# A change to a kernel

A Trainium2 kernel in raw Bass for eight cores. Each change is traced through the code before it is run; then its result is given, and at the end why.

## The inputs

The reference program's inputs, by name, type and shape, before any split over the cores:

~~~text
L0_attn_hidden_states: float32 [4, 256, 512]
L0_attn_q_codes: int32 [512, 4096]
L0_attn_q_scales: float32 [4, 4096]
L0_attn_k_codes: int32 [512, 1024]
L0_attn_k_scales: float32 [4, 1024]
L0_attn_v_codes: int32 [512, 1024]
L0_attn_v_scales: float32 [4, 1024]
L0_attn_o_codes: int32 [4096, 512]
L0_attn_o_scales: float32 [32, 512]
L0_ffn_W_gate: float16 [1792, 512]
L0_ffn_W_up: float16 [1792, 512]
L0_ffn_W_down: float16 [512, 1792]
~~~

## The kernel

This version passes the check below. Parts that the changes do not touch are left out, as marked.

~~~python
from contextlib import ExitStack
import concourse.bass as bass
from concourse import mybir
F32 = mybir.dt.float32
F32R = mybir.dt.float32r
F16 = mybir.dt.float16
I32 = mybir.dt.int32
ALU = mybir.AluOpType
ACT = mybir.ActivationFunctionType
CORES = 8
P = 128
BATCH, SEQ, HID = 4, 256, 512
OWN = BATCH * SEQ // CORES
EARLY = OWN // 2
TILES = SEQ // P
KT = HID // P
NH, NKV = 32, 8
HPG = NH // NKV
GROUPS = NKV
UNITS = 2 + HPG
ROWS = TILES + HPG
ADDED = KT - 1
PAIRS = HPG // 2
PW = P + SEQ
BLOCKS = [slice(0, P), slice(P, PW)]
LAST = GROUPS - 1
SCALED = [(g, 2) for g in range(LAST - 1)] + [(LAST - 1, 0), (LAST - 1, 1), (LAST - 1, 2), (LAST, 1)]
SUMMED = len(SCALED) - 1
VECTOR_HEADS = [(g, h) for g in range(LAST - 2) for h in (0, 1, 3)] + [
    (LAST - 2, 0), (LAST - 2, 3), (LAST - 2, 1), (LAST - 1, 3), (LAST, 0), (LAST, 2), (LAST, 3)]
VECTOR_NORMALISED = [0, LAST - 1, LAST]
TINY = 1e-30
M_DONE = 8
FFN = 1792
MT = FFN // P
CHUNK_TILES = [range(m, m + 2) for m in range(0, MT - 2, 2)] + [range(m, m + 1) for m in (MT - 2, MT - 1)]
CHUNKS = len(CHUNK_TILES)
CHW = 2 * OWN
HALF = HID // 2
DOWN_LOADS = [[slice(2 * c, 2 * c + 2) for c in part] for part in (range(4), range(4, 7))]
DOWN_LAG = 1
SCALE = P ** -0.5
EPS = 1e-5
CLOCK_START, CLOCK_FIRST, CLOCK_NORM, CLOCK_HALVES = 6, 4, 6, 1
OFFSET = -8.0
MASKED = 3.0e38
HIGHEST = 3.4e38
RING = 2
CODES = 3
V_RING = 3
K_BANK = [0, 1]
Q_BANK = [3, 4, 3, 2]
V_BANK = 2
OUT_BANK = [2, 0, 1, 4]
DRAIN_OUT_BANK = [[4, 0, 1, 4], [4, 0, 1, 2], [4, 0, 1]]
LAST_SCORE_BANK = [3, 2]
ROPE_COLS = [slice(0, 4 * P), slice(4 * P, 6 * P)]
ROPE_LAST = [1, 3]
def f(ap):
    return ap.bitcast(F32)
def layer_kernel(nc, x, x_own, kc, vc, vs, qc, us, oc, os_, vs_all, wg, wu, wd, rope_k, rope_q, causal, eye, out):
    with ExitStack() as whole:
        def sem(name):
            return whole.enter_context(nc.semaphore(name))
        def sb(name, shape, dt):
            return whole.enter_context(nc.sbuf_tensor(name, shape, dt))
        def tiles3(ap):
            return ap.rearrange("p (k c) -> p k c", k=KT)
        def ring(name, n, shape, dt):
            return [sb(f"{name}{i}", shape, dt) for i in range(n)]
        ps_u = [whole.enter_context(nc.psum_tensor(f"ps_u{i}", [P, 512], F32)) for i in range(5)]
        ps_s = [whole.enter_context(nc.psum_tensor(f"ps_s{i}", [P, 512], F32)) for i in range(2)]
        ps_pv = whole.enter_context(nc.psum_tensor("ps_pv", [P, 512], F32))
        xn2_banks = [ps_s[0], ps_u[4]]
        y_banks = [ps_pv, ps_s[1]]
        sum_banks = [*ps_s, ps_u[2], ps_u[3]]
        ident = sb("ident", [P, P], F32)
        cos_sb = sb("cos_sb", [P, ROWS * P], F32)
        sin_sb = sb("sin_sb", [P, ROWS * P], F32)
        rope_q_sb = sb("rope_q_sb", [P, 2, OWN], F32)
        mask = sb("mask", [P, PW], F32)
        unit_scale = sb("unit_scale", [P, GROUPS, 1 + HPG, KT], F32)
        out_scale = sb("out_scale", [P, KT, NH], F32)
        out_scale_m = sb("out_scale_m", [P, KT, NH], F32)
        v_scale_all = sb("v_scale_all", [P, NKV * P * KT // P], F32)
        v_most = sb("v_most", [P, 1], F32)
# ... lines 87 to 90 left out
        most = sb("most", [P, 1], F32)
        most_some = sb("most_some", [P, 1], F32)
        most_inv = sb("most_inv", [P, 1], F32)
        x_all = sb("x_all", [P, TILES, HID], F32)
        xn_32 = sb("xn_32", [P, KT, SEQ], F32)
        xn_hi = sb("xn_hi", [P, KT, SEQ], F16)
        xn_lo = sb("xn_lo", [P, KT, SEQ], F16)
        bn = sb("bn", [P, TILES + 1, 6], F32)
        mv = sb("mv", [P, TILES + 1, 2], F32)
        ln = sb("ln", [P, 6, TILES + 1], F32)
        k_codes = ring("k_codes", CODES, [P, KT, P], I32)
        v_codes = ring("v_codes", CODES, [P, KT * P], I32)
        v_scale = ring("v_scale", CODES, [P, KT * P], F32)
        q_codes = sb("q_codes", [P, CODES, HPG, KT, P], I32)
        o_codes = ring("o_codes", RING, [P, HPG, HID], I32)
        wk = ring("wk", RING, [P, KT, P], F16)
        wq = ring("wq", RING, [P, HPG, KT, P], F16)
        wv = ring("wv", RING, [P, KT, P], F32)
        wo = ring("wo", RING, [P, HPG, HID], F16)
        raw = ring("raw", RING, [P, ROWS * P], F32)
        swapped = ring("swapped", RING, [P, ROWS * P], F32)
        roped = ring("roped", RING, [P, ROWS * P], F32)
        v_sb = ring("v_sb", V_RING, [P, TILES, P], F32)
        prob = ring("prob", RING, [P, PAIRS, PW], F32)
        least = sb("least", [P, RING, PAIRS, 2], F32)
        rsum = sb("rsum", [P, RING, PAIRS, 2], F32)
        rinv = sb("rinv", [P, RING, PAIRS, 2], F32)
        prob_t = ring("prob_t", RING, [P, PAIRS, PW], F32)
        heads_hi = ring("heads_hi", RING, [P, PAIRS, TILES, 2, EARLY], F16)
        heads_lo = ring("heads_lo", RING, [P, PAIRS, TILES, 2, EARLY], F16)
        out_t = sb("out_t", [P, KT, OWN], F32)
        out_t_pool = sb("out_t_pool", [P, KT * OWN], F32)
        x_res = x_all[:, 0, :]
        out_scaled = [tiles3(x_all[:, 1, :]), sb("out_scaled1", [P, KT, OWN], F32)]
        gate_16 = q_codes[:].rearrange("p r h k d -> p (r h k d)").bitcast(F16)[:, 0:MT * KT * P].rearrange(
            "p (m k c) -> p m k c", m=MT, k=KT)
        up_16 = sb("up_16", [P, MT, KT, P], F16)
        down_16 = sb("down_16", [P, MT, HID], F16)
        down_32 = sb("down_32", [P, MT, HID], F32R)
        xn2_hi, xn2_lo = xn_hi[:, :, 0:OWN], xn_lo[:, :, 0:OWN]
        h_hi = ring("h_hi", 2, [P, CHW], F32R)
        h_lo = ring("h_lo", 2, [P, CHW], F32R)
        row_bufs = [swapped[t][:, 0:HID] for t in range(TILES)]
        x2, row2, y_sb = x_res, raw[0][:, 0:HID], raw[1][:, 0:HID]
        silu_bufs = [swapped[i][:, 0:CHW] for i in range(2)]
        hidden_bufs = [roped[i][:, 0:CHW] for i in range(2)]
        last_scaled = tiles3(raw[(LAST - 1) % RING][:, 0:HID])
        eps_sb = sb("eps_sb", [P, 1], F32)
        table_probe = sb("table_probe", [P, 4], F32)
        d_x = [sem(f"d_x{t}") for t in range(TILES)]
        d_own, d_id, d_mask, d_us = sem("d_own"), sem("d_id"), sem("d_mask"), sem("d_us")
        d_tab, d_tab_q, tab_q = sem("d_tab"), sem("d_tab_q"), sem("tab_q")
        d_k, d_v = ([sem(f"d_{n}{i}") for i in range(CODES)] for n in "kv")
        d_q = [[sem(f"d_q{i}_{j}") for j in range(PAIRS)] for i in range(CODES)]
        d_o = [sem(f"d_o{i}") for i in range(RING)]
        d_swap = [[sem(f"d_swap{i}_{p}") for p in range(2)] for i in range(RING)]
        d_os, d_vs = sem("d_os"), sem("d_vs")
        d_gate, d_up, d_down, d_out = sem("d_gate"), sem("d_up"), sem("d_down"), sem("d_out")
        ln_bn, ln_mv, ln_chain, ln_row, ln_t = sem("ln_bn"), sem("ln_mv"), sem("ln_chain"), sem("ln_row"), sem("ln_t")
        ln_root, eps_set = sem("ln_root"), sem("eps_set")
        ln_32, ln_hi, ln_lo = sem("ln_32"), sem("ln_hi"), sem("ln_lo")
        k_cast, q_cast, wv_prod, o_cast, o_cast_last, o_cast_v, down_cast = (
            sem(n) for n in ("k_cast", "q_cast", "wv_prod", "o_cast", "o_cast_last", "o_cast_v", "down_cast"))
        m_chain, m_ones, m_mm = sem("m_chain"), sem("m_ones"), sem("m_mm")
        u_mm, u_first, u_acc, v_mm, v_out = sem("u_mm"), sem("u_first"), sem("u_acc"), sem("v_mm"), sem("v_out")
        r_cos, r_sin, r_out = sem("r_cos"), sem("r_sin"), sem("r_out")
        s_mm, s_least, s_exp, s_inv, s_nrm, s_nrm_v = (
            sem(n) for n in ("s_mm", "s_least", "s_exp", "s_inv", "s_nrm", "s_nrm_v"))
        t_mm, t_copy, pv_mm, pv_hi, pv_lo = sem("t_mm"), sem("t_copy"), sem("pv_mm"), sem("pv_hi"), sem("pv_lo")
        o_mm, o_zero, o_acc, o_scaled, o_sum, o_t = (
            sem(n) for n in ("o_mm", "o_zero", "o_acc", "o_scaled", "o_sum", "o_t"))
        f_x2, f_gate, f_up, f_silu, f_h, f_hi, f_lo, f_down, f_y_mm, f_y = (
            sem(n) for n in ("f_x2", "f_gate", "f_up", "f_silu", "f_h", "f_hi", "f_lo", "f_down", "f_y_mm", "f_y"))
        def loaded(g, dmas, slots=CODES):
            return 16 * dmas * (g // slots + 1)
        def of_unit(g, u):
            return UNITS * g + u + 1
        def of_first(g, h=None):
            return (1 + HPG) * g + (1 if h is None else h + 2)
        def of_k(g, k):
            return (1 + HPG) * ADDED * g + k
        def of_q(g, h, k=ADDED):
            return of_k(g, ADDED) + 2 * ADDED * (h // 2) + 2 * (k - 1) + h % 2 + 1
        def of_head(g, h):
            return HPG * g + h + 1
        def of_pair(g, j):
            return 2 * g + j + 1
        def of_block(g, j, b):
            return 2 * PAIRS * g + 2 * j + b + 1
        def of_out(g, h, c=KT - 1):
            return KT * VECTOR_HEADS.index((g, h)) + c + 1
        def out_bank(g, h):
            if (g, h) == (LAST, HPG - 1):
                return ps_pv
            return ps_u[(OUT_BANK if active(g + 3) else DRAIN_OUT_BANK[g - LAST + 2])[h]]
        def score_bank(g, j):
            return ps_s[j] if g < GROUPS - 1 else ps_u[LAST_SCORE_BANK[j]]
        def ucols(u):
            return slice(u * P, (u + 1) * P)
        def of_head_rows(row, h):
            pairs = row[:, TILES * P:].rearrange("p (j t s c) -> p j t s c", j=PAIRS, t=TILES, s=2)
            return pairs[:, h // 2, :, h % 2, :]
        def k_term(k):
            return ps_u[K_BANK[k // 2]][:, (k % 2) * SEQ:(k % 2 + 1) * SEQ]
        def kcols(k):
            return slice(k * P, (k + 1) * P)
        def halves_of(ap):
            return ap.rearrange("p (t c) -> p t c", t=TILES)
        def active(g):
            return 0 <= g < GROUPS
        with nc.Block() as block:
            @block.sync
            def _(sp):
                def load_k(g):
                    n = g % CODES
                    if g >= CODES:
                        sp.wait_ge(k_cast, g - CODES + 1)
                    sp.dma_start(k_codes[n][:], kc[g]).then_inc(d_k[n], 16)
                def load_v(g):
                    n = g % CODES
                    if g >= CODES:
                        sp.wait_ge(wv_prod, g - CODES + 1)
                    sp.dma_start(v_codes[n][:], vc[g]).then_inc(d_v[n], 16)
                    sp.dma_start(v_scale[n][:], vs[g].partition_broadcast(P)).then_inc(d_v[n], 16)
                def load_q(g, j):
                    n, pair = g % CODES, slice(2 * j, 2 * j + 2)
                    if g >= CODES:
                        sp.wait_ge(q_cast, of_pair(g - CODES, j))
                    sp.dma_start(q_codes[:, n, pair], qc[g][:, pair]).then_inc(d_q[n][j], 16)
                def load_o(g):
                    n = g % RING
                    if g >= RING:
                        sp.wait_ge(o_cast, of_pair(g - RING, PAIRS - 1))
                    sp.dma_start(o_codes[n][:], oc[g]).then_inc(d_o[n], 16)
                def load_down(part):
                    for c in DOWN_LOADS[part]:
                        sp.dma_start(down_16[:, c], wd[:, c]).then_inc(d_down, 16)
                def swap_halves(g, p):
                    n, c = g % RING, ROPE_COLS[p]
                    sp.wait_ge(u_acc, of_q(g, ROPE_LAST[p]))
                    if g >= RING:
                        sp.wait_ge(r_out, of_pair(g - RING, p))
                    sp.dma_start(swapped[n][0:64, c], raw[n][64:128, c]).then_inc(d_swap[n][p], 16)
                    sp.dma_start(swapped[n][64:128, c], raw[n][0:64, c]).then_inc(d_swap[n][p], 16)
                for t in range(TILES):
                    sp.dma_start(x_all[:, t, :], x[t]).then_inc(d_x[t], 16)
                sp.dma_start(ident[:], eye).then_inc(d_id, 16)
                sp.dma_start(v_scale_all[:], vs_all).then_inc(d_vs, 16)
                sp.dma_start(unit_scale[:], us).then_inc(d_us, 16)
                load_k(0)
                load_q(0, 0)
                load_q(0, 1)
                load_v(0)
                sp.dma_start(rope_q_sb[:], rope_q).then_inc(d_tab_q, 16)
                for n, table in enumerate((cos_sb, sin_sb)):
                    sp.dma_start(table[:, 0:SEQ], rope_k[n]).then_inc(d_tab, 16)
                load_k(1)
                sp.dma_start(out_scale[:], os_).then_inc(d_os, 16)
                load_q(1, 0)
                load_q(1, 1)
                load_k(2)
                sp.dma_start(mask[:], causal).then_inc(d_mask, 16)
                for i in range(GROUPS):
                    swap_halves(i, 0)
                    if active(i + 1):
# ... lines 256 to 274 left out
                sp.dma_start(x_res, x_own).then_inc(d_own, 16)
                sp.wait_ge(q_cast, of_pair(GROUPS - 1, PAIRS - 1))
                sp.dma_start(gate_16, wg).then_inc(d_gate, 16)
                sp.dma_start(up_16[:], wu).then_inc(d_up, 16)
                for i in range(2):
                    half = slice(i * HALF, (i + 1) * HALF)
                    sp.wait_ge(f_y, i + 1)
                    sp.dma_start(out[:, half], y_sb[:, half]).then_inc(d_out, 16)
                sp.wait_ge(d_out, 32)
            @block.scalar
            def _(act):
                def copy(out, in_):
                    return act.activation(out, in_, ACT.Copy)
                def tables_of_queries():
                    act.wait_ge(d_tab_q, 16)
                    for n, table in enumerate((cos_sb, sin_sb)):
                        one = halves_of(rope_q_sb[:, n]).unsqueeze(2).broadcast_to([P, TILES, 2, EARLY])
                        for j in range(PAIRS):
                            pair = table[:, (TILES + 2 * j) * P:(TILES + 2 * j + 2) * P]
                            copy(pair.rearrange("p (t s c) -> p t s c", t=TILES, s=2), one).then_inc(tab_q, 1)
                def cast_q(g, j):
                    pair = slice(2 * j, 2 * j + 2)
                    act.wait_ge(d_q[g % CODES][j], loaded(g, 1))
                    if g == 1:
                        act.wait_ge(q_cast, PAIRS)
                    if g >= RING:
                        act.wait_ge(u_mm, of_unit(g - RING, 2 + 2 * j + 1))
                    act.activation(wq[g % RING][:, pair], q_codes[:, g % CODES, pair], ACT.Copy, bias=OFFSET).then_inc(q_cast, 1)
                def cast_o(g, j):
                    n, pair = g % RING, slice(2 * j, 2 * j + 2)
                    if j == 0:
                        act.wait_ge(d_o[n], loaded(g, 1, RING))
                    if g >= RING:
                        act.wait_ge(o_mm, of_head(g - RING, 2 * j + 1))
                    act.activation(wo[n][:, pair], o_codes[n][:, pair], ACT.Copy, bias=OFFSET).then_inc(o_cast, 1)
                def raw_free(g, p):
                    if g >= RING:
                        act.wait_ge(d_swap[g % RING][p], loaded(g - RING, 2, RING))
                        act.wait_ge(r_cos, of_pair(g - RING, p))
                def first_k(g):
                    if g == 0:
                        act.wait_ge(d_us, 16)
                    act.wait_ge(u_mm, of_unit(g, 0))
                    raw_free(g, 0)
                    act.activation(raw[g % RING][:, 0:SEQ], k_term(0), ACT.Copy, scale=unit_scale[:, g, 0, 0:1]).then_inc(u_first, 1)
                def first_q(g, h):
                    act.wait_ge(u_mm, of_unit(g, 2 + h))
                    raw_free(g, h // 2)
                    act.activation(of_head_rows(raw[g % RING], h), halves_of(ps_u[Q_BANK[h]][:, kcols(0)]), ACT.Copy,
                                   scale=unit_scale[:, g, 1 + h, 0:1]).then_inc(u_first, 1)
                def v_to_sbuf(g):
                    act.wait_ge(v_mm, g + 1)
                    if g >= V_RING:
                        act.wait_ge(pv_mm, g - V_RING + 1)
                    copy(v_sb[g % V_RING][:].rearrange("p t d -> p (t d)"), ps_u[V_BANK][:, 0:TILES * P]).then_inc(v_out, 1)
                def exps(g, j):
                    n = g % RING
                    act.wait_ge(s_least, of_block(g, j, 1))
                    for b in range(2):
                        p = prob[n][:, j, BLOCKS[b]]
                        act.activation(p, p, ACT.Exp, bias=least[:, n, j, b:b + 1], scale=-1.0,
                                       accum_out=rsum[:, n, j, b:b + 1]).then_inc(s_exp, 1)
                def prob_t_to_sbuf(g, j):
                    act.wait_ge(t_mm, of_pair(g, j))
                    if g >= RING:
                        act.wait_ge(pv_mm, g - RING + 1)
                    copy(prob_t[g % RING][:, j, :], ps_s[j][:, 0:PW]).then_inc(t_copy, 1)
                def heads_to_sbuf(g):
                    act.wait_ge(pv_mm, g + 1)
                    if g == 0:
                        act.wait_ge(m_chain, M_DONE)
                    if g >= RING:
                        act.wait_ge(o_mm, of_head(g - RING, HPG - 1))
                    act.activation(heads_hi[g % RING][:].rearrange("p j t s c -> p (j t s c)"), ps_pv[:], ACT.Copy,
                                   scale=most_inv[:]).then_inc(pv_hi, 1)
                def scale_output(n):
                    g, h = SCALED[n]
                    to = out_scaled[n % RING] if n < SUMMED else last_scaled
                    act.wait_ge(o_mm, of_head(g, h))
                    if RING <= n < SUMMED:
                        act.wait_ge(o_sum, n - RING + 1)
                    for c in range(KT):
                        act.activation(to[:, c, :], out_bank(g, h)[:, kcols(c)], ACT.Copy,
                                       scale=out_scale_m[:, c, HPG * g + h:HPG * g + h + 1]).then_inc(o_scaled, 1)
                def normed_hi(t):
                    act.wait_ge(ln_t, t + 1)
                    copy(xn_hi[:, :, ucols(t)], tiles3(ps_s[t][:])).then_inc(ln_hi, 1)
                def root(first, tiles):
                    act.wait_ge(ln_mv, first + tiles)
                    own = slice(first, first + tiles)
                    act.activation(ln[:, 0, own], mv[:, own, 1], ACT.Sqrt, bias=eps_sb[:]).then_inc(ln_root, 1)
                act.wait_ge(eps_set, 1)
                act.activation(table_probe[:, 0:1], eps_sb[:], ACT.Sqrt)
                root(0, TILES)
                act.activation(table_probe[:, 1:2], eps_sb[:], ACT.Exp)
                for t in range(TILES):
                    normed_hi(t)
                for t in range(TILES):
                    act.wait_ge(ln_lo, t + 1)
                    copy(xn_32[:, :, ucols(t)], tiles3(ps_s[t][:])).then_inc(ln_32, 1)
                first_k(0)
                for i in range(GROUPS):
                    g, b, s, o = i, i - 1, i - 2, i - 3
                    first_q(g, 0)
                    first_q(g, 1)
                    if i == 0:
                        tables_of_queries()
                    if i == 2:
                        cast_q(g, 1)
                    if active(o):
                        cast_o(o, 1)
                    if active(s):
                        prob_t_to_sbuf(s, 0)
                    if active(g + 1) and i > 2:
                        cast_q(g + 1, 0)
                    if active(s):
                        prob_t_to_sbuf(s, 1)
                    if s == 0:
                        cast_q(g + 1, 0)
                        heads_to_sbuf(s)
# ... lines 395 to 431 left out
                for i in range(2):
                    act.wait_ge(ln_t, TILES + i + 1)
                    copy(xn2_hi[:, 2 * i:2 * i + 2], halves_of(xn2_banks[i][:, 0:HALF])).then_inc(ln_hi, 1)
                for c, tiles in enumerate(CHUNK_TILES):
                    cols = slice(0, len(tiles) * OWN)
                    act.wait_ge(f_gate, c + 1)
                    if c >= 2:
                        act.wait_ge(f_h, c - 1)
                    act.activation(silu_bufs[c % 2][:, cols], ps_u[c % 2][:, cols], ACT.Silu).then_inc(f_silu, 1)
                    act.wait_ge(f_h, c + 1)
                    if c >= 2:
                        act.wait_ge(f_down, c - 1)
                    copy(h_hi[c % 2][:, cols], hidden_bufs[c % 2][:, cols]).then_inc(f_hi, 1)
            @block.vector
            def _(dve):
# ... lines 447 to 461 left out
                def statistics(first, rows):
                    for t, row in enumerate(rows, first):
                        if first == 0:
                            dve.wait_ge(d_x[t], 16)
                        dve.bn_stats(bn[:, t, :], row).then_inc(ln_bn, 1)
                    for t in range(first, first + len(rows)):
                        dve.wait_ge(ln_bn, t + 1)
                        dve.bn_aggr(mv[:, t, :], bn[:, t, :]).then_inc(ln_mv, 1)
                def normalise(t, rows, to):
                    dve.tensor_scalar(to, rows, mv[:, t, 0:1], ln[:, 5, t:t + 1], ALU.subtract, ALU.mult).then_inc(ln_row, 1)
                def product(out, codes, scale):
                    return dve.scalar_tensor_tensor(out=out, in0=codes, scalar=OFFSET, in1=scale, op0=ALU.add, op1=ALU.mult)
                def v_weights(g):
                    n = g % CODES
                    dve.wait_ge(d_v[n], loaded(g, 2))
                    if g >= RING:
                        dve.wait_ge(v_mm, g - RING + 1)
                    product(wv[g % RING][:].rearrange("p k d -> p (k d)"), v_codes[n][:], v_scale[n][:]).then_inc(wv_prod, 1)
                def add_output(g, h):
                    dve.wait_ge(o_mm, of_head(g, h))
                    for c in range(KT):
                        if g == 0 and h == 0:
                            dve.wait_ge(o_zero, 2)
                        else:
                            dve.wait_ge(o_acc, of_out(g, h, c) - KT)
                        dve.scalar_tensor_tensor(
                            out=out_t[:, c, :], in0=out_bank(g, h)[:, kcols(c)],
                            scalar=out_scale_m[:, c, HPG * g + h:HPG * g + h + 1], in1=out_t[:, c, :],
                            op0=ALU.mult, op1=ALU.add).then_inc(o_acc, 1)
                def cast_last_o():
                    n, pair = LAST % RING, slice(2, 4)
                    dve.wait_ge(d_o[n], loaded(LAST, 1, RING))
                    dve.wait_ge(o_mm, of_head(LAST - RING, 3))
                    dve.tensor_scalar(wo[n][:, pair], o_codes[n][:, pair], OFFSET, None, ALU.add).then_inc(o_cast_v, 1)
                def heads_rest(g):
                    n = g % RING
                    dve.wait_ge(pv_hi, g + 1)
                    hi, lo = (b[n][:].rearrange("p j t s c -> p (j t s c)") for b in (heads_hi, heads_lo))
                    dve.scalar_tensor_tensor(out=lo, in0=ps_pv[:], scalar=most_inv[:], in1=hi,
                                             op0=ALU.mult, op1=ALU.subtract).then_inc(pv_lo, 1)
                def largest_v_scale():
                    dve.wait_ge(d_vs, 16)
                    dve.tensor_reduce(v_most[:], v_scale_all[:], op=ALU.max, axis=mybir.AxisListType.X).then_inc(m_chain, 1)
                    dve.tensor_reduce(v_least[:], v_scale_all[:], op=ALU.min, axis=mybir.AxisListType.X).then_inc(m_chain, 1)
                    dve.wait_ge(m_chain, 2)
                    dve.scalar_tensor_tensor(out=v_size[:], in0=v_least[:], scalar=-1.0, in1=v_most[:],
                                             op0=ALU.mult, op1=ALU.max).then_inc(m_chain, 1)
                    dve.wait_ge(m_chain, 3)
                    dve.tensor_scalar(v_diag[:], ident[:], v_size[:], None, ALU.mult).then_inc(m_chain, 1)
                def largest_v_scale_inverse():
                    dve.wait_ge(m_mm, 1)
                    dve.tensor_reduce(most[:], ps_pv[:, 0:P], op=ALU.max, axis=mybir.AxisListType.X).then_inc(m_chain, 1)
                    dve.wait_ge(m_chain, 5)
                    dve.tensor_scalar(most_some[:], most[:], TINY, None, ALU.max).then_inc(m_chain, 1)
                    dve.wait_ge(m_chain, 6)
                    dve.reciprocal(most_inv[:], most_some[:]).then_inc(m_chain, 1)
                    dve.wait_ge(d_os, 16)
                    dve.tensor_scalar(out_scale_m[:], out_scale[:], most_some[:], None, ALU.mult).then_inc(m_chain, 1)
                    dve.wait_ge(m_chain, M_DONE)
                def other_term_k(g, k):
                    row = raw[g % RING][:, 0:SEQ]
                    if k == 1:
                        dve.wait_ge(u_first, of_first(g))
                    else:
                        dve.wait_ge(u_mm, of_unit(g, 1))
                        dve.wait_ge(u_acc, of_k(g, k - 1))
                    dve.scalar_tensor_tensor(out=row, in0=k_term(k), scalar=unit_scale[:, g, 0, k:k + 1], in1=row,
                                             op0=ALU.mult, op1=ALU.add).then_inc(u_acc, 1)
                def other_terms_q(g, j):
                    for k in range(1, KT):
                        for h in (2 * j, 2 * j + 1):
                            if k == 1:
                                dve.wait_ge(u_first, of_first(g, h))
                            else:
                                dve.wait_ge(u_acc, of_q(g, h, k - 1))
                            row = of_head_rows(raw[g % RING], h)
                            dve.scalar_tensor_tensor(
                                out=row, in0=halves_of(ps_u[Q_BANK[h]][:, kcols(k)]), scalar=unit_scale[:, g, 1 + h, k:k + 1],
                                in1=row, op0=ALU.mult, op1=ALU.add).then_inc(u_acc, 1)
                def maxima(g, j):
                    n = g % RING
                    if g == 0:
                        dve.wait_ge(d_mask, 16)
                    if g >= RING:
                        dve.wait_ge(t_mm, of_pair(g - RING, j))
                    dve.wait_ge(s_mm, of_pair(g, j))
                    for b, cols in enumerate(BLOCKS):
                        dve.tensor_tensor_reduce(
                            out=prob[n][:, j, cols], in0=score_bank(g, j)[:, cols], in1=mask[:, cols],
                            scale=1.0, scalar=HIGHEST, op0=ALU.add, op1=ALU.min,
                            accum_out=least[:, n, j, b:b + 1]).then_inc(s_least, 1)
                def inverse_sums(g):
                    n = g % RING
                    dve.wait_ge(s_exp, of_block(g, PAIRS - 1, 1))
                    dve.reciprocal(rinv[:, n], rsum[:, n]).then_inc(s_inv, 1)
                def normalise_probs(g):
                    n = g % RING
                    dve.wait_ge(s_inv, g + 1)
                    for j in range(PAIRS):
                        for b, cols in enumerate(BLOCKS):
                            dve.tensor_scalar(prob[n][:, j, cols], prob[n][:, j, cols], rinv[:, n, j, b:b + 1], None,
                                              ALU.mult).then_inc(s_nrm_v, 1)
# ... lines 564 to 655 left out
            def _(pool):
                def cast_k(g):
                    pool.wait_ge(d_k[g % CODES], loaded(g, 1))
                    if g >= RING:
                        pool.wait_ge(u_mm, of_unit(g - RING, 1))
                    pool.tensor_scalar(wk[g % RING][:], k_codes[g % CODES][:], OFFSET, 1.0, ALU.add, ALU.mult).then_inc(k_cast, 1)
                def rope_cos_part(g, p):
                    n, c = g % RING, ROPE_COLS[p]
                    pool.wait_ge(u_acc, of_q(g, ROPE_LAST[p]))
                    if g >= RING:
                        pool.wait_ge(s_mm, of_pair(g - RING, 1))
                    pool.tensor_tensor(roped[n][:, c], raw[n][:, c], cos_sb[:, c], ALU.mult).then_inc(r_cos, 1)
                def rope_sin_part(g, p):
                    n, c = g % RING, ROPE_COLS[p]
                    pool.wait_ge(d_swap[n][p], loaded(g, 2, RING))
                    pool.tensor_tensor(swapped[n][:, c], swapped[n][:, c], sin_sb[:, c], ALU.mult).then_inc(r_sin, 1)
                    pool.wait_ge(r_cos, of_pair(g, p))
                    pool.wait_ge(r_sin, of_pair(g, p))
                    pool.tensor_tensor(roped[n][:, c], roped[n][:, c], swapped[n][:, c], ALU.add).then_inc(r_out, 1)
                def normalise_probs(g):
                    n = g % RING
                    pool.wait_ge(s_inv, g + 1)
                    for j in range(PAIRS):
                        for b, cols in enumerate(BLOCKS):
                            pool.tensor_scalar(prob[n][:, j, cols], prob[n][:, j, cols], rinv[:, n, j, b:b + 1], 1.0,
                                               ALU.mult, ALU.mult).then_inc(s_nrm, 1)
                def sum_output(n):
                    pool.wait_ge(o_scaled, KT * (n + 1))
                    if n:
                        pool.wait_ge(o_sum, n)
                    pool.tensor_tensor(out_t_pool[:], out_t_pool[:], out_scaled[n % RING][:].rearrange("p c t -> p (c t)"),
                                       ALU.add).then_inc(o_sum, 1)
                def cast_first_q(j):
                    pair = slice(2 * j, 2 * j + 2)
                    pool.wait_ge(d_q[0][j], loaded(0, 1))
                    pool.tensor_scalar(wq[0][:, pair], q_codes[:, 0, pair], OFFSET, 1.0, ALU.add, ALU.mult).then_inc(q_cast, 1)
                def cast_last_o(g, j):
                    n, pair = g % RING, slice(2 * j, 2 * j + 2)
                    pool.wait_ge(d_o[n], loaded(g, 1, RING))
                    pool.wait_ge(o_mm, of_head(g - RING, 2 * j + 1))
                    pool.tensor_scalar(wo[n][:, pair], o_codes[n][:, pair], OFFSET, 1.0, ALU.add, ALU.mult).then_inc(o_cast_last, 1)
                def cast_down(m):
                    pool.tensor_scalar(down_32[:, m, :], down_16[:, m, :], 1.0, 1.0, ALU.mult, ALU.mult).then_inc(down_cast, 1)
# ... lines 699 to 732 left out
            def _(pe):
                def outputs_read(g, h):
                    if active(g):
                        if (g, h) in SCALED:
                            pe.wait_ge(o_scaled, KT * (SCALED.index((g, h)) + 1))
                        else:
                            pe.wait_ge(o_acc, of_out(g, h))
                def k_unit(g, u):
                    if g == 0:
                        pe.wait_ge(ln_lo, TILES)
                    pe.wait_ge(k_cast, g + 1)
                    if g:
                        pe.wait_ge(u_acc, of_k(g - 1, 2 * u + 1))
                    outputs_read(g - 4, 1 + u)
                    for k in (2 * u, 2 * u + 1):
                        for part in (xn_hi, xn_lo):
                            mm = pe.matmul(k_term(k), wk[g % RING][:, k, :], part[:, k, :], start=part is xn_hi, stop=part is xn_lo)
                    mm.then_inc(u_mm, 1)
                def q_unit(g, h):
                    pe.wait_ge(q_cast, of_pair(g, h // 2))
                    if h == 0 and g:
                        pe.wait_ge(u_acc, of_q(g - 1, 2))
                    if h == 1:
                        if g:
                            pe.wait_ge(u_acc, of_q(g - 1, 1))
                        outputs_read(g - 4, 3)
                    if h == 2:
                        pe.wait_ge(u_acc, of_q(g, 0))
                    if h == 3:
                        if g:
                            pe.wait_ge(v_out, g)
                        outputs_read(g - 3, 0)
                    for k in range(KT):
                        for part in (xn_hi, xn_lo):
                            mm = pe.matmul(halves_of(ps_u[Q_BANK[h]][:, kcols(k)]), wq[g % RING][:, h, k, :],
                                           halves_of(part[:, k, :])[:, :, 0:EARLY], start=part is xn_hi, stop=part is xn_lo)
                    mm.then_inc(u_mm, 1)
                def v_unit(g):
                    n = g % RING
                    pe.wait_ge(wv_prod, g + 1)
                    pe.wait_ge(u_acc, of_q(g, 3))
                    if g == 0:
                        pe.wait_ge(ln_32, TILES)
                    for t in range(TILES):
                        for k in range(KT):
                            mm = pe.matmul(ps_u[V_BANK][:, ucols(t)], xn_32[:, k, ucols(t)], wv[n][:, k, :],
                                           start=k == 0, stop=k == KT - 1)
                    mm.then_inc(v_mm, 1)
                def scores(g, j):
                    n = g % RING
                    queries = roped[n][:, TILES * P:].rearrange("p (j t c) -> p j t c", j=PAIRS, t=TILES)
                    pe.wait_ge(r_out, of_pair(g, j))
                    if g == GROUPS - 1:
                        pe.wait_ge(u_acc, of_q(g, 3))
                        if j:
                            pe.wait_ge(v_out, GROUPS)
                    elif g:
                        pe.wait_ge(t_copy, of_pair(g - 1, j))
                    for b, cols in enumerate(BLOCKS):
                        mm = pe.matmul(score_bank(g, j)[:, cols], queries[:, j, b, :],
                                       roped[n][:, 0:P * (b + 1)], start=True, stop=True)
                    mm.then_inc(s_mm, 1)
                def transposes(g, j):
                    n = g % RING
                    if g not in VECTOR_NORMALISED:
                        pe.wait_ge(s_nrm, of_block(g - 1, j, 1))
                    else:
                        pe.wait_ge(s_nrm_v, of_block(VECTOR_NORMALISED.index(g), j, 1))
                    if g == LAST:
                        pe.wait_ge(t_copy, of_pair(g - 1, j))
                    for c in range(PW // P):
                        mm = pe.transpose(ps_s[j][:, kcols(c)], prob[n][:, j, kcols(c)], ident[:])
                    mm.then_inc(t_mm, 1)
                def values(g):
                    n, v = g % RING, g % V_RING
                    pe.wait_ge(t_copy, of_pair(g, 1))
                    pe.wait_ge(v_out, g + 1)
                    if g:
                        pe.wait_ge(pv_lo, g)
                    else:
                        pe.wait_ge(m_chain, 5)
                    to = ps_pv[:].rearrange("p (j c) -> p j c", j=PAIRS)
                    pe.matmul(to, v_sb[v][:, 0, :], prob_t[n][:, :, 0:2 * P], start=True, stop=False)
                    pe.matmul(to[:, :, P:], v_sb[v][:, 1, :], prob_t[n][:, :, 2 * P:], start=False,
                              stop=True).then_inc(pv_mm, 1)
                def output(g, h):
                    n = g % RING
                    if h == 0:
                        pe.wait_ge(pv_lo, g + 1)
                    if g < LAST - 1:
                        pe.wait_ge(o_cast, of_pair(g, h // 2))
                    elif (g, h // 2) == (LAST, 1):
                        pe.wait_ge(o_cast_v, 1)
                    else:
                        pe.wait_ge(o_cast_last, of_pair(g - LAST + 1, h // 2))
                    if not active(g + 3):
                        if (g, h) == (LAST - 2, 3):
                            outputs_read(g, 0)
                        elif (g, h) == (LAST - 1, 3):
                            pe.wait_ge(s_least, of_block(LAST, PAIRS - 1, 1))
                        elif h < 3:
                            outputs_read(g - 1, 3 if h == 0 and g < LAST else h)
                    elif h == 0:
                        pe.wait_ge(v_out, g + 3)
                    else:
                        pe.wait_ge(u_acc, (of_k(g + 3, 1), of_k(g + 3, 3), of_q(g + 3, 1))[h - 1])
                    for c in range(KT):
                        for part in (heads_hi, heads_lo):
                            mm = pe.matmul(halves_of(out_bank(g, h)[:, kcols(c)]), wo[n][:, h, kcols(c)],
                                           part[n][:, h // 2, :, h % 2, :], start=part is heads_hi, stop=part is heads_lo)
                    mm.then_inc(o_mm, 1)
                def to_columns(t, rows, bank, tiles=KT):
                    pe.wait_ge(ln_row, t + 1)
                    for k in range(tiles):
                        mm = pe.transpose(bank[:, kcols(k)], rows[:, kcols(k)], ident[:])
                    mm.then_inc(ln_t, 1)
                def keep_clock_up(bank, products):
                    for _ in range(products):
                        pe.matmul(bank[:, 0:SEQ], ones[:], out_t_pool[:, 0:SEQ], start=True, stop=True)
                pe.wait_ge(m_ones, 1)
                pe.wait_ge(o_zero, 1)
                keep_clock_up(ps_pv, CLOCK_START)
                pe.wait_ge(d_id, 16)
                for t in range(TILES):
                    to_columns(t, row_bufs[t], ps_s[t])
                k_unit(0, 0)
                k_unit(0, 1)
                pe.wait_ge(m_chain, 4)
                pe.matmul(ps_pv[:, 0:P], ones[:], v_diag[:], start=True, stop=True).then_inc(m_mm, 1)
                for i in range(GROUPS):
                    b, s, o = i - 1, i - 2, i - 3
                    q_unit(i, 0)
                    q_unit(i, 1)
                    if active(o):
                        output(o, 0)
                        output(o, 1)
                    if i == 0:
                        pe.wait_ge(ln_32, TILES)
                        keep_clock_up(ps_s[0], CLOCK_FIRST)
                    if s == 0:
                        pe.wait_ge(m_chain, 5)
                        keep_clock_up(ps_pv, CLOCK_FIRST // 2)
                    if active(s):
                        transposes(s, 0)
                    if active(o):
                        output(o, 2)
                    if active(s):
                        transposes(s, 1)
                    if s == 0:
                        keep_clock_up(ps_pv, CLOCK_FIRST // 2)
                        values(s)
                    q_unit(i, 2)
# ... lines 885 to 931 left out
                def gate_up(c):
                    weights = ((gate_16, ps_u[c % 2], f_gate), (up_16, ps_u[2 + c % 2], f_up))
                    def products(w, bank, m, part):
                        for k in range(KT):
                            mm = pe.matmul(bank[:, m * OWN:(m + 1) * OWN], w[:, CHUNK_TILES[c][m], k, :], part[:, k, :],
                                           start=k == 0 and part is xn2_hi, stop=k == KT - 1 and part is xn2_lo)
                        return mm
# ... lines 939 to 945 left out
                    for w, bank, done in weights:
                        if c >= 2:
                            pe.wait_ge(f_silu if done is f_gate else f_h, c - 1)
                        for m in range(c == 0, len(CHUNK_TILES[c])):
                            products(w, bank, m, xn2_hi)
# ... lines 951 to 973 left out
def kernel(**inputs):
# ... lines 975 to 978 left out
    def halves(w):
        return w.reshape(w.shape[0], -1, P // 2, 2).swapaxes(2, 3).reshape(w.shape)
    k_s = halves(a["k_scales"]).reshape(KT, NKV, 1, P)
    q_s = halves(a["q_scales"]).reshape(KT, NKV, HPG, P)
    shared = {
        "kc": halves(a["k_codes"]).reshape(KT, P, NKV, P).transpose(2, 1, 0, 3),
        "vc": a["v_codes"].reshape(KT, P, NKV, P).transpose(2, 1, 0, 3).reshape(NKV, P, -1),
        "vs": a["v_scales"].reshape(KT, NKV, P).transpose(1, 0, 2).reshape(NKV, -1),
        "qc": halves(a["q_codes"]).reshape(KT, P, NKV, HPG, P).transpose(2, 1, 3, 0, 4),
        "us": np.concatenate([k_s, q_s], 2).transpose(3, 1, 2, 0),
# ... lines 989 to 1000 left out
    def allowed(queries, keys):
        return np.tile(np.where(keys[None, :] <= queries[:, None], 0.0, MASKED).astype(np.float32), (2, 1))
# ... lines 1003 to 1010 left out
            "rope_q": (np.stack([cos_q, sin_q], 1) * -SCALE).astype(np.float32),
            "causal": np.concatenate([allowed(own[0:EARLY], order[0:P]), allowed(own[EARLY:], order)], 1),
        }))
    hidden = a["hidden_states"]
    in_maps = []
    for core in range(CORES):
        order, own, tables = kinds[core % 2]
        tokens = hidden[core // 2]
        in_maps.append({
            "x": np.ascontiguousarray(tokens[order].reshape(TILES, P, HID)), "x_own": np.ascontiguousarray(tokens[own]),
            **tables, **shared,
        })
    nc = bacc.Bacc("TRN2", target_bir_lowering=False, num_devices=CORES)
    names = ["x", "x_own", "kc", "vc", "vs", "qc", "us", "oc", "os", "vs_all", "wg", "wu", "wd", "rope_k", "rope_q", "causal", "eye"]
    args = [nc.dram_tensor(n, in_maps[0][n].shape, mybir.dt.from_np(in_maps[0][n].dtype), kind="ExternalInput").ap()
            for n in names]
    y = nc.dram_tensor("y", (OWN, HID), F32, kind="ExternalOutput").ap()
    layer_kernel(nc, *args, y)
    r = run_bass_kernel_spmd(nc, in_maps, core_ids=list(range(CORES)))
    result = np.empty((BATCH, SEQ, HID), np.float32)
    for core in range(CORES):
        result[core // 2, kinds[core % 2][1]] = r.results[core]["y"]
    return result
~~~

## The check

Each version is built for the chip and then run in the instruction-level simulator with its race detector on. The run must end, and the outputs must be finite and agree with the reference within bounds. A version can fail by a data race, a semaphore race, a deadlock, NaN or inf, wrong values, a read of memory that it has not written, or a refusal by the build. The simulator fills memory that was never written with NaN and refuses most reads of bytes that still belong to an earlier tile.

## Change 1, to the kernel above

~~~diff
--- before.py
+++ after.py
@@ -71,6 +71,7 @@
         ps_u = [whole.enter_context(nc.psum_tensor(f"ps_u{i}", [P, 512], F32)) for i in range(5)]
         ps_s = [whole.enter_context(nc.psum_tensor(f"ps_s{i}", [P, 512], F32)) for i in range(2)]
         ps_pv = whole.enter_context(nc.psum_tensor("ps_pv", [P, 512], F32))
+        spread_banks = [ps_s[0], ps_s[1], ps_u[2], *([ps_s[0], ps_s[1]] * 2), ps_s[0]]
         xn2_banks = [ps_s[0], ps_u[4]]
         y_banks = [ps_pv, ps_s[1]]
         sum_banks = [*ps_s, ps_u[2], ps_u[3]]
@@ -100,7 +101,7 @@
         ln = sb("ln", [P, 6, TILES + 1], F32)
         k_codes = ring("k_codes", CODES, [P, KT, P], I32)
         v_codes = ring("v_codes", CODES, [P, KT * P], I32)
-        v_scale = ring("v_scale", CODES, [P, KT * P], F32)
+        v_scale = sb("v_scale", [P, GROUPS, KT * P], F32)
         q_codes = sb("q_codes", [P, CODES, HPG, KT, P], I32)
         o_codes = ring("o_codes", RING, [P, HPG, HID], I32)
         wk = ring("wk", RING, [P, KT, P], F16)
@@ -112,6 +113,7 @@
         roped = ring("roped", RING, [P, ROWS * P], F32)
         v_sb = ring("v_sb", V_RING, [P, TILES, P], F32)
         prob = ring("prob", RING, [P, PAIRS, PW], F32)
+        v_scale_rows = prob[1][:].rearrange("p j c -> p (j c)")[0:GROUPS, 0:KT * P]
         least = sb("least", [P, RING, PAIRS, 2], F32)
         rsum = sb("rsum", [P, RING, PAIRS, 2], F32)
         rinv = sb("rinv", [P, RING, PAIRS, 2], F32)
@@ -144,7 +146,8 @@
         d_q = [[sem(f"d_q{i}_{j}") for j in range(PAIRS)] for i in range(CODES)]
         d_o = [sem(f"d_o{i}") for i in range(RING)]
         d_swap = [[sem(f"d_swap{i}_{p}") for p in range(2)] for i in range(RING)]
-        d_os, d_vs = sem("d_os"), sem("d_vs")
+        d_os, d_vs, d_vs_rows = sem("d_os"), sem("d_vs"), sem("d_vs_rows")
+        spread_mm, spread_out = sem("spread_mm"), sem("spread_out")
         d_gate, d_up, d_down, d_out = sem("d_gate"), sem("d_up"), sem("d_down"), sem("d_out")
         ln_bn, ln_mv, ln_chain, ln_row, ln_t = sem("ln_bn"), sem("ln_mv"), sem("ln_chain"), sem("ln_row"), sem("ln_t")
         ln_root, eps_set = sem("ln_root"), sem("eps_set")
@@ -211,7 +214,6 @@
                     if g >= CODES:
                         sp.wait_ge(wv_prod, g - CODES + 1)
                     sp.dma_start(v_codes[n][:], vc[g]).then_inc(d_v[n], 16)
-                    sp.dma_start(v_scale[n][:], vs[g].partition_broadcast(P)).then_inc(d_v[n], 16)
                 def load_q(g, j):
                     n, pair = g % CODES, slice(2 * j, 2 * j + 2)
                     if g >= CODES:
@@ -235,6 +237,7 @@
                 for t in range(TILES):
                     sp.dma_start(x_all[:, t, :], x[t]).then_inc(d_x[t], 16)
                 sp.dma_start(ident[:], eye).then_inc(d_id, 16)
+                sp.dma_start(v_scale_rows, vs).then_inc(d_vs_rows, 16)
                 sp.dma_start(v_scale_all[:], vs_all).then_inc(d_vs, 16)
                 sp.dma_start(unit_scale[:], us).then_inc(d_us, 16)
                 load_k(0)
@@ -285,6 +288,9 @@
             def _(act):
                 def copy(out, in_):
                     return act.activation(out, in_, ACT.Copy)
+                def spread_to_sbuf(g):
+                    act.wait_ge(spread_mm, g + 1)
+                    copy(v_scale[:, g, :], spread_banks[g][:]).then_inc(spread_out, 1)
                 def tables_of_queries():
                     act.wait_ge(d_tab_q, 16)
                     for n, table in enumerate((cos_sb, sin_sb)):
@@ -372,13 +378,22 @@
                 for t in range(TILES):
                     act.wait_ge(ln_lo, t + 1)
                     copy(xn_32[:, :, ucols(t)], tiles3(ps_s[t][:])).then_inc(ln_32, 1)
+                spread_to_sbuf(0)
+                spread_to_sbuf(1)
                 first_k(0)
+                spread_to_sbuf(2)
                 for i in range(GROUPS):
                     g, b, s, o = i, i - 1, i - 2, i - 3
                     first_q(g, 0)
                     first_q(g, 1)
                     if i == 0:
+                        spread_to_sbuf(3)
+                        spread_to_sbuf(4)
                         tables_of_queries()
+                        spread_to_sbuf(5)
+                    if i == 1:
+                        spread_to_sbuf(6)
+                        spread_to_sbuf(7)
                     if i == 2:
                         cast_q(g, 1)
                     if active(o):
@@ -473,10 +488,11 @@
                     return dve.scalar_tensor_tensor(out=out, in0=codes, scalar=OFFSET, in1=scale, op0=ALU.add, op1=ALU.mult)
                 def v_weights(g):
                     n = g % CODES
-                    dve.wait_ge(d_v[n], loaded(g, 2))
+                    dve.wait_ge(d_v[n], loaded(g, 1))
+                    dve.wait_ge(spread_out, g + 1)
                     if g >= RING:
                         dve.wait_ge(v_mm, g - RING + 1)
-                    product(wv[g % RING][:].rearrange("p k d -> p (k d)"), v_codes[n][:], v_scale[n][:]).then_inc(wv_prod, 1)
+                    product(wv[g % RING][:].rearrange("p k d -> p (k d)"), v_codes[n][:], v_scale[:, g, :]).then_inc(wv_prod, 1)
                 def add_output(g, h):
                     dve.wait_ge(o_mm, of_head(g, h))
                     for c in range(KT):
@@ -761,6 +777,8 @@
                     if h == 3:
                         if g:
                             pe.wait_ge(v_out, g)
+                        else:
+                            pe.wait_ge(spread_out, 3)
                         outputs_read(g - 3, 0)
                     for k in range(KT):
                         for part in (xn_hi, xn_lo):
@@ -788,6 +806,8 @@
                             pe.wait_ge(v_out, GROUPS)
                     elif g:
                         pe.wait_ge(t_copy, of_pair(g - 1, j))
+                    else:
+                        pe.wait_ge(spread_out, GROUPS)
                     for b, cols in enumerate(BLOCKS):
                         mm = pe.matmul(score_bank(g, j)[:, cols], queries[:, j, b, :],
                                        roped[n][:, 0:P * (b + 1)], start=True, stop=True)
@@ -849,6 +869,14 @@
                 def keep_clock_up(bank, products):
                     for _ in range(products):
                         pe.matmul(bank[:, 0:SEQ], ones[:], out_t_pool[:, 0:SEQ], start=True, stop=True)
+                def spread(g):
+                    if g == 0:
+                        pe.wait_ge(d_vs_rows, 16)
+                        pe.wait_ge(ln_32, TILES)
+                    if g >= 3:
+                        pe.wait_ge(spread_out, g - 1 if g > 4 else g - 2)
+                    pe.matmul(spread_banks[g][:], ident[0:GROUPS, g:g + 1].broadcast_to([GROUPS, P]), v_scale_rows,
+                              start=True, stop=True).then_inc(spread_mm, 1)
                 pe.wait_ge(m_ones, 1)
                 pe.wait_ge(o_zero, 1)
                 keep_clock_up(ps_pv, CLOCK_START)
@@ -859,6 +887,9 @@
                 k_unit(0, 1)
                 pe.wait_ge(m_chain, 4)
                 pe.matmul(ps_pv[:, 0:P], ones[:], v_diag[:], start=True, stop=True).then_inc(m_mm, 1)
+                spread(0)
+                spread(1)
+                spread(2)
                 for i in range(GROUPS):
                     b, s, o = i - 1, i - 2, i - 3
                     q_unit(i, 0)
@@ -867,8 +898,12 @@
                         output(o, 0)
                         output(o, 1)
                     if i == 0:
-                        pe.wait_ge(ln_32, TILES)
-                        keep_clock_up(ps_s[0], CLOCK_FIRST)
+                        spread(3)
+                        spread(4)
+                        spread(5)
+                    if i == 1:
+                        spread(6)
+                        spread(7)
                     if s == 0:
                         pe.wait_ge(m_chain, 5)
                         keep_clock_up(ps_pv, CLOCK_FIRST // 2)
@@ -1020,7 +1055,7 @@
             "x": np.ascontiguousarray(tokens[order].reshape(TILES, P, HID)), "x_own": np.ascontiguousarray(tokens[own]),
             **tables, **shared,
         })
-    nc = bacc.Bacc("TRN2", target_bir_lowering=False, num_devices=CORES)
+    nc = bacc.Bacc("TRN2", target_bir_lowering=False, num_devices=CORES, dynamic_dma_scratch_size=2048)
     names = ["x", "x_own", "kc", "vc", "vs", "qc", "us", "oc", "os", "vs_all", "wg", "wu", "wd", "rope_k", "rope_q", "causal", "eye"]
     args = [nc.dram_tensor(n, in_maps[0][n].shape, mybir.dt.from_np(in_maps[0][n].dtype), kind="ExternalInput").ap()
             for n in names]
~~~

### Trace

1. Hunks in order.
   - `spread_banks`: eight entries, s0, s1, u2, s0, s1, s0, s1, s0.
   - `v_scale`: from a ring of 3 to one tensor `[P, 8, 512]`.
   - `v_scale_rows`: view of `prob[1]`, partitions 0 to 7, 512 columns.
   - Semaphores `d_vs_rows`, `spread_mm`, `spread_out`.
   - `load_v`: broadcast DMA dropped. New SP DMA `v_scale_rows <- vs`.
   - ACT: `spread_to_sbuf(g)`, eight calls.
   - DVE `v_weights`: `loaded(g, 1)`, `spread_out`, new operand.
   - PE: waits in `q_unit` h=3 and in `scores`. `spread(g)`, eight calls; the clock block on `ps_s[0]` with its `ln_32` wait removed.
   - Builder: `dynamic_dma_scratch_size=2048`.

2. Space. The ring held 3 × 2048 = 6144 B per partition; the new tensor holds 8 × 2048 = 16384 B, so growth is 10240 B. The Trainium skill's SBUF page gives a 16 KiB descriptor carveout; the argument names 2048 B, which would free 14336 B. Net: 4096 B less than the passing version, if the argument sizes that carveout. That scratch serves DMAs from Pool. No printed Pool line issues one; lines 699 to 732 are left out.

3. View and DMA. `prob[1]` is `[P, 2, 384]`, flattened to 768 columns, and 0:512 fits. `vs` is reshaped to `(NKV, -1)` = (8, 512), fp32. Shapes agree, start partition is 0, and `d_vs_rows` has one DMA of 16, waited at 16 before `spread(0)`. Both the write and the read are thus ordered, and no other initial writer of `prob[1]` is printed.

4. The operands of `spread`. The stationary is `ident[0:8, g:g+1]` broadcast to `[8, 128]`: step 0 along the free dim, partition dim untouched. The moving operand is `[8, 512]`, the output `[128, 512]` fp32, exactly one 2 KiB bank. Result: out[m, n] = sum over k of ident[k, g] · rows[k, n] = rows[g, n], which is what the broadcast DMA gave. `ident` is ready, since PE waited `d_id` 16 earlier. `start=True, stop=True` covers the whole bank, so no old bits matter.

5. Do the spreads overwrite unread banks?
   - g=0 waits `ln_32` 2. Each `ln_32` copy waits `ln_lo`, so both readers of `ps_s[0]` and `ps_s[1]` from the first norm have finished. g=1 follows on the same queue.
   - g=2 writes u2, which nothing printed has used by then.
   - g=3 (s0) waits `spread_out` 1: copy 0 done. g=4 (s1) waits 2: copy 1 done.
   - g=5 (s0, last used by 3) waits g-1 = 4: copy 3 done. g=6 (s1, by 4) waits 5. g=7 (s0, by 5) waits 6.
   Every reuse is behind the copy of its previous tenant, as the counts are raised only by ACT in order 0..7. ACT's call order is 0, 1, `first_k(0)`, 2, then 3, 4, tables, 5, then 6, 7: also in order.

6. Who takes these banks next? u2: `q_unit(0, 3)` has Q_BANK 2, and waits `spread_out` 3, so copy 2 is done. `v_unit(0)` waits `u_acc` of `of_q(0, 3)`, later still. s0 and s1: `scores(0, j)` waits `spread_out` 8. DVE reads scores behind `s_mm`. No bank × quadrant has two engines at once.

7. Can `scores(0)` waiting for 8 hang? Its call lies in left-out lines, so its place must follow from the passing code. `scores(g, j)` for g from 1 to 6 waits `t_copy(g-1, j)`, and in the loop `transposes(s)` runs at i = s+2. Hence scores(1) cannot come before the transposes of i=2, consistent with scores(b) at i = b+1. For g=0 that is i=1, after the printed start of the body where `spread(6)` and `spread(7)` stand. The definition of `b` in the PE loop, unused in its printed part, supports this.

8. Run the PE and ACT queues together. PE i=0: q(0,0), q(0,1), `spread(3)`, where ACT copies 0 to 2 need only earlier PE work. `spread(5)` needs copy 3; ACT reaches it after `first_q(0,0)` and `first_q(0,1)`, whose `u_mm` counts are already issued. ACT copy 5 needs only `spread(5)`. At i=1 `spread(6)` and `spread(7)` need counts 5 and 6, reached by ACT in i=0. Copies 6 and 7 need `first_q(1,0)` and `(1,1)` before them, and PE issues those units first. `raw_free` does nothing for g<2. No cycle between these two.

9. Does DVE close one? `first_k(0)` now stands behind copies 0 and 1, hence behind PE's `m_chain` 4 from `largest_v_scale`. If DVE ran `other_term_k(0, 1)` or `v_weights(0)` before `largest_v_scale`, a cycle would follow; likewise `v_weights(0)` before the `ln_lo` work. The deciding DVE order is left out (564 to 655). The chain needs `d_vs`, loaded before the weights, and PE already blocks at `m_chain` 4 ahead of every q unit. This remains open but nothing printed forms the cycle. For later trips, `v_weights(1)` needs 2, `v_weights(2)` needs 3, and v_weights(7) needs 8, reached in i=1.

10. `v_weights` counts. Each slot now gets one DMA per load: g=0 waits 16, g=3 waits 32, g=7 (slot 1, loads 1, 4, 7) waits 48. `load_v(g)` still waits `wv_prod` g-2 before refilling codes. `v_scale[:, g, :]` is never refilled, so it needs no guard. Its fp32 `[128, 512]` matches `v_codes[n]`, and both inputs start at partition 0.

11. When is `prob[1]` overwritten? First by `maxima(1, 0)`, which waits `s_mm` for scores(1, 0). That is behind scores(0), which waited `spread_out` 8, thus behind every PE read of `v_scale_rows`. Exps on slot 1 come after. The alias is clean.

12. The removed block. Its `ln_32` wait also stood before v_unit(0), which has its own. Its products into `ps_s[0]` had no reader. Semaphores grow by three, with a single incrementing engine or DMA each.

13. Weighing. No printed line gives a race or wrong value. The riskiest new access is the PE reuse of s0 and s1 for scores after the spreads, closed by `pe.wait_ge(spread_out, GROUPS)`; the alias in `prob[1]` hangs on the same line. What is left is a hang through the unseen DVE order, and the scratch argument. The forecast is a pass.

Verdict before the run: it passes the check (chance of passing: 82 in 100).

### Result

The version passed the check. It also gave the right result on a Trainium2 chip.

## Why change 1 passed

A near version failed with a data race:

~~~text
RaceCondition: Single-core race (core 0)
READ(raw1) without proper synchronization with prior op WRITE(raw1) which is DVE instruction #36, but this READ is only synchronized with DVE instructions through #33.
Prior Instruction I-773 : DVE TensorScalarPtr wait:S[u_acc]>=17 out=[dt.float32@raw1_set:[[768, 128], [1, 256]]] in=[dt.float32@ps_u1_set+256:[[512, 128], [1, 256]], dt.float32@unit_scale_set+23:[[160, 128], [1, 1]], dt.float32@raw1_set:[[768, 128], [1, 256]]] op0=AluOpType.mult reverse0=False op1=AluOpType.add reverse1=False apply_transpose=False is_tensor_scalar_addr=False is_scalar_tensor_tensor=True is_tensor_tensor_scan=False negate_second_output=False  update:S[u_acc]++1
[cut]
~~~

From that version to this one:

~~~diff
--- before.py
+++ after.py
@@ -110,9 +110,9 @@
         wo = ring("wo", RING, [P, HPG, HID], F16)
         raw = ring("raw", RING, [P, ROWS * P], F32)
-        v_scale_rows = raw[1][0:GROUPS, 0:KT * P]
         swapped = ring("swapped", RING, [P, ROWS * P], F32)
         roped = ring("roped", RING, [P, ROWS * P], F32)
         v_sb = ring("v_sb", V_RING, [P, TILES, P], F32)
         prob = ring("prob", RING, [P, PAIRS, PW], F32)
+        v_scale_rows = prob[1][:].rearrange("p j c -> p (j c)")[0:GROUPS, 0:KT * P]
         least = sb("least", [P, RING, PAIRS, 2], F32)
         rsum = sb("rsum", [P, RING, PAIRS, 2], F32)
~~~

The easiest place to break is where the eight rows sit while `spread(6)` and `spread(7)` still have to read them in trip 1. The view on `prob[1]` holds. Its first printed overwriter is `maxima(1, 0)`, behind `dve.wait_ge(s_mm, of_pair(g, j))`, a count of 3 that `scores(1, 0)` gives. That unit waits `t_copy` 1, so it follows `transposes(0, 0)` of trip 2 and, on the same PE queue, both spreads. The Trainium skill's TensorE page says matmuls complete in program order.

The near version kept the rows in `raw[1]`. I-773 is `other_term_k(1, 3)`: it waits `u_acc` at `of_k(1, 2)` = 17, reads `ps_u1` at column 256, and leaves `u_acc` at 18. It adds into columns 0:256 of `raw[1]`, where the rows lay. Before `spread(6)`, PE waits on `u_acc` that are printed reach at most `of_q(0, 3)` = 15 (`v_unit(0)`), three short of 18, just as #33 is three short of #36. The message does not name the reader; it is likely `spread(6)`.

Making the reader wait for I-773 would not have kept the rows, since K terms replace them; an order would help only if every writer of those bytes waited for the last spread. The deciding rule is in the code: borrowed bytes must have no other writer between their load and their last read. Moving the view is what gives that.

The trace in hindsight. The forecast was right. Step 11 decided it: `maxima(1, 0)` comes behind `s_mm` from `scores(1, 0)`, after all spreads.

Step 13 is false in "the alias in `prob[1]` hangs on the same line". That line, `pe.wait_ge(spread_out, GROUPS)`, guards the banks against ACT's copies. The alias rests on PE order and the `s_mm` wait, and would be ordered without it.

Step 7 placed `scores(0, j)` in trip 1 by inference, and step 9 left the DVE order open; both rest on left-out lines. The finished run settles that neither hangs. The build also settles the space doubt of step 2.

To carry over. When a scratch view borrows a buffer for operands read over several loop trips, find that buffer's first real writer and check that it is ordered after the last borrowed read, not merely after the load.
